# A change to a kernel

A Trainium2 kernel in Tile for eight cores. Each change is traced through the code before it is run; then its result is given, and at the end why.

## The inputs

From the reference program:

~~~python
kernel_name = 'mk_seq_postln_d1_jaxref_r4_8566f2'
~~~

The reference program's inputs, by name, type and shape, before any split over the cores:

~~~text
L0_attn_q: bfloat16 [4, 2048, 256]
L0_attn_in_proj_weight: bfloat16 [768, 256]
L0_attn_in_proj_bias: bfloat16 [768]
L0_attn_out_w: bfloat16 [256, 256]
L0_attn_out_b: bfloat16 [256]
L0_attn_rel_pe: bfloat16 [129, 16]
L0_ffn_Wr: bfloat16 [8, 256]
L0_ffn_Wqkv: bfloat16 [8, 256, 384]
L0_ffn_Wo: bfloat16 [8, 128, 256]
~~~

## The kernel

This version passes the check below. Parts that the changes do not touch are left out, as marked.

~~~python
import numpy as np
import ml_dtypes
import concourse.bass as bass
import concourse.tile as tile
from concourse import mybir
from concourse.kernels.custom_comms.mesh import (
    tile_mesh_allgather_device,
    tile_mesh_alltoall_device,
)
F32 = mybir.dt.float32
F16 = mybir.dt.float16
BF = mybir.dt.bfloat16
ACTF = mybir.ActivationFunctionType
OP = mybir.AluOpType
AX = mybir.AxisListType
GROUPS = [list(range(8))]
NB = 4
L = 2048
E = 256
PITCH = 384
# ... lines 21 to 26 left out
def _host_constants():
    bf = ml_dtypes.bfloat16
    c = {}
    c["identb"] = np.eye(128, dtype=np.float32).astype(bf)
    c["nidentb"] = (-np.eye(128, dtype=np.float32)).astype(bf)
    c["identf"] = np.eye(128, dtype=np.float32)
    c["ident64"] = np.concatenate([np.eye(64)] * 2, 0).astype(np.float16)
    c["trib"] = np.triu(np.ones((128, 128), np.float32), 1).astype(bf)
    place = np.zeros((32, 2, 128), np.float32)
    psel = np.zeros((128, 64), np.float16)
    dmask = np.zeros((32, 2), np.float32)
    col = np.zeros((128, 2), np.float32)
    for r in range(32):
        for t in range(2):
            place[r, 0, 64 * t + r] = 1.0
            place[r, 1, 64 * t + 32 + r] = 0.25
            psel[64 * t + r, 32 * t + r] = 1.0
        dmask[r, r // 16] = 0.25
    for h in range(2):
        col[64 * h + 16 : 64 * h + 32, 0] = 1.0
    col[:, 1] = np.arange(128)
    c["place"] = place
    c["psel"] = psel
    c["dmask"] = dmask
    c["cols"] = col
    c["iota256"] = np.tile(np.arange(256, dtype=np.float32), (128, 1)).astype(bf)
    inv = 1.0 / 10000.0 ** (np.arange(32, dtype=np.float64) * 2.0 / 64)
    pos = np.arange(L).reshape(16, 128).T
    ang = (pos[..., None].astype(np.float32) * inv.astype(np.float32)).astype(np.float64)
    c["rope"] = np.concatenate([np.cos(ang), np.sin(ang)], -1).astype(np.float32).astype(bf)
    i = np.arange(128)
    c["causal"] = np.where(i[:, None] >= i[None], 0.0, -1e30).astype(np.float32)
# ... lines 59 to 64 stand in the diff
    def setup(self):
        tc, nc, ins = self.tc, self.nc, self.ins
        cp = self.cp
# ... lines 68 to 87 stand in the diff
            nc.sync.dma_start(out=brow[:], in_=ib[bass.ds(pid * 32, 32), :])
# ... lines 89 to 101 stand in the diff
        self.W = cp.tile([128, 2, 96], BF, name="W")
        pv = self.psm("pv", BF)
        for j in range(2):
            for i, sec in enumerate((1, 0, 2)):
                nc.tensor.transpose(pv[:, 96 * j + 32 * i : 96 * j + 32 * i + 32], wrow[:, sec, 128 * j : 128 * j + 128], self.identb[0:32, 0:32])
        pv3 = pv[:, 0:192].rearrange("p (j c) -> p j c", j=2)
        nc.vector.tensor_copy(out=self.W[:], in_=pv3)
        nc.vector.tensor_scalar(out=self.W[:, :, 32:64], in0=pv3[:, :, 32:64], scalar1=0.25, scalar2=None, op0=OP.mult)
        drep = self.sp.tile([128, 2, 64], F32, name="drep")
        nc.vector.memset(drep[:], 0.0)
        nc.vector.tensor_tensor(
            out=drep[:, :, 0:48].rearrange("p h (b d) -> p h b d", b=3),
            in0=rel[:].unsqueeze(1).unsqueeze(1).broadcast_to([128, 2, 3, 16]),
            in1=r0b[:].unsqueeze(1).unsqueeze(1).broadcast_to([128, 2, 3, 16]),
# ... lines 116 to 122 stand in the diff
        nc.vector.tensor_tensor(out=self.T[:], in0=pt[:, 0:128], in1=th[:], op=OP.subtract)
        delta = self.sp.tile([32, 1], F32, name="delta")
# ... lines 125 to 131 stand in the diff
        nc.vector.tensor_copy(out=bfl[:], in_=brow[:])
        pw = self.psm("pw")
        for j in range(2):
            nc.tensor.matmul(pw[:, 2 * j : 2 * j + 2], wf[:, 128 * j : 128 * j + 128], dm[:, 0, 0:2], start=(j == 0), stop=True, skip_group_check=True)
        self.WC = cp.tile([128, 2, 2, 32], BF, name="WC")
        nc.vector.memset(self.WC[:], 0.0)
        pw3 = pw[:, 0:4].rearrange("p (j c) -> p j c", j=2)
        nc.vector.tensor_copy(out=self.WC[:, 0, :, 0:2], in_=pw3)
        nc.vector.tensor_tensor(out=self.WC[:, 1, :, 0:2], in0=pw3, in1=self.WC[:, 0, :, 0:2], op=OP.subtract)
        r0rep = self.sp.tile([1, 2, 64], F32, name="r0rep")
        nc.vector.memset(r0rep[:], 0.0)
        nc.vector.tensor_copy(
            out=r0rep[:, :, 0:32].rearrange("p t (h d) -> p t h d", h=2),
            in_=r0b[0:1, :].unsqueeze(1).unsqueeze(1).broadcast_to([1, 2, 2, 16]))
        r0f = r0rep[:].rearrange("p h d -> p (h d)")
        pb = self.psm("pb")
        nc.tensor.matmul(pb[:, 0:1], place[:, 0, :], bfl[:, 1:2], start=True, stop=False, skip_group_check=True)
        nc.tensor.matmul(pb[:, 0:1], place[:, 1, :], bfl[:, 0:1], start=False, stop=False, skip_group_check=True)
        nc.tensor.matmul(pb[:, 0:1], r0f, ones1[:, 0:1], start=False, stop=True, skip_group_check=True)
        nc.tensor.matmul(pb[:, 1:2], r0f, ones1[:, 0:1], start=False, stop=True, skip_group_check=True)
        nc.tensor.matmul(pb[:, 2:3], dm[:].rearrange("p r c -> p (r c)"), bfl[:, 0:1], start=False, stop=True, skip_group_check=True)
        bq2 = self.sp.tile([1, 2, 32], F32, name="bq2")
        nc.vector.tensor_scalar(out=bq2[:, 0, :], in0=brow2[:, 0, :], scalar1=0.25, scalar2=None, op0=OP.mult)
        nc.vector.tensor_copy(out=bq2[:, 1, :], in_=brow2[:, 2, :])
        nc.tensor.matmul(pb[:, 64:128], ones1[:], bq2[:].rearrange("p a b -> p (a b)"), start=False, stop=True, skip_group_check=True)
        self.bias = cp.tile([128, 3], F32, name="bias")
        nc.vector.tensor_copy(out=self.bias[:], in_=pb[:, 0:3])
# ... lines 159 to 168 stand in the diff
        self.KTb = [cp.tile([128, L], F16, name=f"KT{i}") for i in range(2)]
        self.QTb = [cp.tile([128, L], F16, name=f"QT{i}") for i in range(2)]
        for t in self.KTb:
            nc.gpsimd.memset(t[:], 1.0)
        for t in self.QTb:
            nc.gpsimd.memset(t[:], 0.0)
        self.VT = [cp.tile([128, 16, 2, 33], F16, name=f"VT{i}") for i in range(2)]
        for t in self.VT:
            nc.gpsimd.memset(t[:], 1.0)
        self.cc = cc
        self.load = load
# ... lines 180 to 190 stand in the diff
        self.iotap = cp.tile([128, 2], F32, name="iotap")
        nc.vector.tensor_copy(out=self.iotap[:, 0:1], in_=self.cols[:, 1:2])
        nc.vector.tensor_scalar(out=self.iotap[:, 1:2], in0=self.cols[:, 1:2], scalar1=128.0, scalar2=None, op0=OP.add)
        self.onesb = cp.tile([128, 128], BF, name="onesb")
        nc.vector.memset(self.onesb[:], 1.0)
        self.nhalf = cp.tile([128, 1], F32, name="nhalf")
        nc.vector.memset(self.nhalf[:], -0.5)
        ow = self.sp.tile([128, 2, E], BF, name="ow")
        nc.sync.dma_start(out=ow[:], in_=ins["L0_attn_out_w"].rearrange("(a p) e -> p a e", p=128))
# ... lines 200 to 206 stand in the diff
        nc.sync.dma_start(out=obr[:], in_=ins["L0_attn_out_b"][:].unsqueeze(0))
        self.obr = obr
        wr = self.sp.tile([8, E], BF, name="wr")
        nc.sync.dma_start(out=wr[:], in_=ins["L0_ffn_Wr"][:, :])
        wrf = self.sp.tile([8, E], F32, name="wrf")
        nc.vector.tensor_copy(out=wrf[:], in_=wr[:])
        pr = self.psm("pr")
        for j in range(2):
            nc.tensor.transpose(pr[:, 8 * j : 8 * j + 8], wrf[:, 128 * j : 128 * j + 128], self.identf[0:8, 0:8])
        self.WR = cp.tile([128, 2, 8], F32, name="WR")
        nc.vector.tensor_copy(out=self.WR[:], in_=pr[:, 0:16].rearrange("p (j c) -> p j c", j=2))
        sq = self.sp.tile([128, 2, 8], F32, name="sq")
        nc.vector.tensor_tensor(out=sq[:], in0=self.WR[:], in1=self.WR[:], op=OP.mult)
        onesf = self.sp.tile([128, 128], F32, name="onesf")
# ... lines 221 to 224 left out
        n8 = self.sp.tile([128, 8], F32, name="n8")
        nc.vector.tensor_tensor(out=n8[:], in0=pn[:, 0:8], in1=self.emask[:], op=OP.mult)
        n1 = self.sp.tile([128, 1], F32, name="n1")
        nc.vector.tensor_reduce(out=n1[:], in_=n8[:], op=OP.add, axis=AX.X)
        half = self.sp.tile([128, 1], F32, name="half")
        nc.vector.memset(half[:], 0.5)
        bnd = self.sp.tile([128, 1], F32, name="bnd")
        nc.gpsimd.tensor_tensor(out=bnd[:], in0=n1[:], in1=half[:], op=OP.pow)
        self.lo0 = cp.tile([128, 1], F32, name="lo0")
        nc.vector.tensor_scalar(out=self.lo0[:], in0=bnd[:], scalar1=-16.2, scalar2=-1e-6, op0=OP.mult, op1=OP.add)
        self.steps = []
        self.iw = []
        for k in range(6):
# ... lines 238 to 244 stand in the diff
        nc.vector.tensor_scalar(out=self.th0[:], in0=self.iw[0][:], scalar1=self.lo0[:], scalar2=None, op0=OP.add)
        self.wqkv = cp.tile([128, 2, 384], BF, name="wqkv")
# ... lines 247 to 269 stand in the diff
                    nc.vector.tensor_copy(out=xT[:, j, 1024 * i : 1024 * i + 1024], in_=p[:])
# ... lines 271 to 294 stand in the diff
            e1 = self.wp.tile([128, 512], F16, name="e1", tag="e1", bufs=1)
            nc.vector.tensor_tensor(out=e1[:], in0=H[:, 0:512], in1=H[:, 512:1024], op=op)
            nc.vector.tensor_tensor(out=e1[:, 0:256], in0=e1[:, 0:256], in1=e1[:, 256:512], op=op)
            nc.vector.tensor_tensor(out=e1[:, 0:128], in0=e1[:, 0:128], in1=e1[:, 128:256], op=op)
            e2 = self.wp.tile([128, 1], F32, name="e2", tag="e2")
            nc.vector.tensor_reduce(out=e2[:], in_=e1[:, 0:128], op=op, axis=AX.X)
            nc.vector.tensor_tensor(out=ext[:, i : i + 1], in0=e2[:], in1=self.bias[:, 1:2], op=OP.subtract)
# ... lines 302 to 308 stand in the diff
        for i, op in enumerate((OP.max, OP.min)):
            nc.vector.tensor_tensor(out=exb[:, i, :], in0=pe[:, 64 * i : 64 * i + 32], in1=ex2[:, i, :], op=op)
        yield
        VT = self.VT[b % 2]
        mexp = self.mexp[b % 2]
        for i in range(2):
            p = self.psm("pqv")
            for t in range(8):
                for j in range(2):
                    nc.tensor.matmul(p[:, 64 * t : 64 * t + 64], xT[:, j, 1024 * i + 128 * t : 1024 * i + 128 * t + 128], self.W[:, j, 32:96],
                                     start=(t == 0 and j == 0), stop=(j == 1), skip_group_check=True)
            qv = self.wp.tile([128, 8, 64], F32, name="qv", tag="qv", bufs=1)
            nc.vector.tensor_tensor(out=qv[:], in0=p[:].rearrange("p (t c) -> p t c", t=8), in1=self.bqv[:].unsqueeze(1).broadcast_to([128, 8, 64]), op=OP.add)
            yield
# ... lines 323 to 325 left out
            nc.vector.tensor_tensor(out=vs[:, :, :, 16:32], in0=vv, in1=vs[:, :, :, 0:16], op=OP.subtract)
            g1 = self.wp.tile([128, 8, 32], F32, name="g1", tag="g1", bufs=1)
            g2 = self.wp.tile([128, 8, 32], F32, name="g2", tag="g2", bufs=1)
            nc.vector.tensor_tensor(out=g1[:], in0=qv[:, :, 0:32], in1=exb[:, 0:1, :].broadcast_to([128, 8, 32]), op=OP.mult)
            nc.vector.tensor_tensor(out=g2[:], in0=qv[:, :, 0:32], in1=exb[:, 1:2, :].broadcast_to([128, 8, 32]), op=OP.mult)
# ... lines 331 to 333 left out
            nc.vector.tensor_scalar(out=mexp[:, 8 * i : 8 * i + 8, 2:4], in0=gm[:], scalar1=1.0, scalar2=4.5, op0=OP.add, op1=OP.max)
            yield
        p = self.psm("pq")
        for j in range(2):
            for i in range(2):
                for r in range(4):
                    nc.tensor.matmul(p[32 * r : 32 * r + 32, :], self.WC[:, i, j, :], xT[:, j, 512 * r : 512 * r + 512],
# ... lines 341 to 370 stand in the diff
                else:
                    r32 = self.wp.tile([128, 4, 128], F32, name="r32", tag="r32")
# ... lines 373 to 387 stand in the diff
        KT, QT, C = self.KT[b], self.QT[b], self.C[b]
        S = self.pst.tile([128, 2, 512], F32, name="S", tag="S")
        bound = min(max(128 * k - 64 - 512 * m, 0), 512)
        ks = slice(128 * k, 128 * k + 128)
        mms = []
        if bound > 0:
            mms.append((slice(0, bound), 64))
        if bound < 512:
            mms.append((slice(bound, 512), 62))
        for x, (sl, rows) in enumerate(mms):
            for h in range(2):
                nc.tensor.matmul(S[:, h, sl], KT[64 * h : 64 * h + rows, ks], QT[64 * h : 64 * h + rows, 512 * m + sl.start : 512 * m + sl.stop],
                                 start=(x == 0), stop=True, skip_group_check=True)
# ... lines 401 to 410 stand in the diff
        return P
    def values(self, b, m, k, P, first, last):
        nc = self.nc
        VT = self.VT[b % 2]
        if first:
            self.acc = [self.pa.tile([128, 512], F32, name=f"acc{r}", tag=f"acc{r}") for r in range(2)]
        for h in range(2):
            for qb in range(4):
                for r in range(2):
                    c0 = (qb * 2 + h) * 33
                    nc.tensor.matmul(self.acc[r][:, c0 : c0 + 33], P[64 * r : 64 * r + 64, 512 * h + 128 * qb : 512 * h + 128 * qb + 128],
                                     VT[64 * r : 64 * r + 64, k, h, :], start=(first and h == 0 and qb == 0), stop=True, skip_group_check=True)
        if not last:
# ... lines 424 to 430 left out
        nc.vector.tensor_tensor(out=t1[:].rearrange("p a b c -> p (a b c)"), in0=self.acc[1][:, 0:264], in1=t0[:], op=OP.add)
        rl = self.wp.tile([128, 4, 2, 1], F32, name="rl", tag="rl")
        nc.vector.reciprocal(out=rl[:], in_=t1[:, :, :, 32:33])
        nc.vector.tensor_tensor(out=t1[:, :, :, 0:16], in0=t1[:, :, :, 0:16], in1=t1[:, :, :, 16:32], op=OP.add)
        so = 4 * (m % 2)
        nc.vector.tensor_tensor(out=osend[:, so : so + 4, :].rearrange("p a (h d) -> p a h d", h=2), in0=t1[:, :, :, 0:16],
                                in1=rl[:].broadcast_to([128, 4, 2, 16]), op=OP.mult)
    def main(self):
        pend = []
        for b in range(NB):
            n = 0
            for m in range(4):
                bandk = [k for k in range(16) if 4 * m - 1 <= k <= 4 * m + 4]
                order = [k for k in range(16) if k not in bandk] + bandk
                for i, k in enumerate(order):
# ... lines 446 to 452 left out
                    pend.append((b, m, k, P, i == 0, i == 15))
                    yield b, n, done
# ... lines 455 to 457 left out
    def layernorm(self, y, out):
# ... lines 459 to 464 left out
        nc.vector.tensor_scalar(out=ve[:], in0=mv[:, 1:2], scalar1=1e-5, scalar2=None, op0=OP.add)
        rs = wp.tile([128, 1], F32, name="bnrs", tag="bnrs")
        nc.gpsimd.tensor_tensor(out=rs[:], in0=ve[:], in1=self.nhalf[:], op=OP.pow)
        nc.vector.tensor_scalar(out=out, in0=y, scalar1=mv[:, 0:1], scalar2=rs[:], op0=OP.subtract, op1=OP.mult)
    def post_x(self, b, a):
        nc, tc, fp, wp = self.nc, self.tc, self.fp, self.wp
        orecv = fp.tile([128, 8, 32], F32, name="orecv", tag="orecv")
        tile_mesh_alltoall_device(tc, orecv[:], self.osend[b, a][:], replica_groups=GROUPS)
        x0 = fp.tile([128, E], BF, name="x0", tag="x0")
        src = self.ins["L0_attn_q"][b].rearrange("(r p) e -> r p e", p=128)
        nc.sync.dma_start(out=x0[:], in_=src[bass.ds(self.pid + 8 * a, 1)].rearrange("o p e -> (o p) e"))
        for _ in range(DELAY):
# ... lines 477 to 483 stand in the diff
        nc.vector.tensor_tensor(out=ol[:], in0=p[:, 0:256], in1=oh[:], op=OP.subtract)
        yield
        p = self.psm("pj")
        for i, o in enumerate((oh, ol)):
            for j in range(2):
                nc.tensor.matmul(p[:, 0:256], o[:, 128 * j : 128 * j + 128], self.OW[:, j, :], start=(i == 0 and j == 0), stop=False)
        nc.tensor.matmul(p[:, 0:256], self.onesb[0:1, :], self.obr[:], start=False, stop=True)
        y = wp.tile([128, E], F32, name="y", tag="y")
        nc.vector.tensor_tensor(out=y[:], in0=p[:, 0:256], in1=x0[:], op=OP.add)
        x = fp.tile([128, E], F32, name="xown", tag="xown", bufs=4)
        self.layernorm(y[:], x[:])
        self.xown[b, a] = x
# ... lines 496 to 502 stand in the diff
        nc.vector.tensor_copy(out=snd[:, 0:128].bitcast(BF), in_=x[:])
        yield
        p = self.psm("plg")
        for j in range(2):
            nc.tensor.matmul(p[:, 0:8], xf[:, 128 * j : 128 * j + 128], self.WR[:, j, :], start=(j == 0), stop=(j == 1))
        nc.vector.tensor_copy(out=snd[:, 128:136], in_=p[:, 0:8])
        xall = fp.tile([128, 8, 136], F32, name="xall", tag="xall")
        tile_mesh_allgather_device(tc, xall[:], snd[:], "R p f -> S p R f", replica_groups=GROUPS)
        self.xall[b, a] = xall
        for _ in range(DELAY if a else 1):
            yield
    def post_f(self, b):
        nc, tc, fp, wp = self.nc, self.tc, self.fp, self.wp
        xall = [self.xall[b, a] for a in range(2)]
        last = b == NB - 1
        lg = wp.tile([128, 16, 8], F32, name="lg", tag="lg")
        for a in range(2):
            nc.vector.tensor_tensor(out=lg[:, 8 * a : 8 * a + 8, :], in0=xall[a][:, :, 128:136],
                                    in1=self.emask[:].unsqueeze(1).broadcast_to([128, 8, 8]), op=OP.mult)
        v = wp.tile([128, 16], F32, name="v", tag="v")
        nc.vector.tensor_reduce(out=v[:], in_=lg[:], op=OP.add, axis=AX.X)
        lo, th = self.lo0, self.th0
        for k in range(6):
            ge = wp.tile([128, 15, 16], F32, name="ge", tag="ge")
            nc.vector.tensor_tensor(out=ge[:], in0=v[:].unsqueeze(1).broadcast_to([128, 15, 16]), in1=th[:].unsqueeze(2).broadcast_to([128, 15, 16]), op=OP.is_ge)
            ct = wp.tile([128, 15], BF, name="ct", tag="ct")
            with nc.allow_low_precision(reason="counts up to 16 are exact"):
                nc.vector.tensor_reduce(out=ct[:], in_=ge[:], op=OP.add, axis=AX.X)
            yield
            yield
            p = self.psm("pct")
            nc.tensor.matmul(p[:, 0:15], self.onesb[:], ct[:], start=True, stop=True)
            if k < 5:
                nxt = wp.tile([128, 15], F32, name="nxt", tag="nxt")
                nc.vector.tensor_scalar(out=nxt[:], in0=self.iw[k + 1][:], scalar1=lo[:], scalar2=None, op0=OP.add)
            ok = wp.tile([128, 15], F32, name="ok", tag="ok")
            n = wp.tile([128, 1], F32, name="nok", tag="nok")
            nc.vector.tensor_scalar(out=ok[:], in0=p[:, 0:15], scalar1=256.0, scalar2=0.0, op0=OP.is_ge, op1=OP.add, accum_out=n[:])
            if k < 5:
                th = wp.tile([128, 15], F32, name="thr", tag="thr")
                nc.vector.scalar_tensor_tensor(out=th[:], in0=n[:].broadcast_to([128, 15]), scalar=self.steps[k][:], in1=nxt[:], op0=OP.mult, op1=OP.add)
            lo2 = wp.tile([128, 1], F32, name="lo", tag="lo")
            nc.vector.scalar_tensor_tensor(out=lo2[:], in0=n[:], scalar=self.steps[k][:], in1=lo[:], op0=OP.mult, op1=OP.add)
            lo = lo2
        sel = wp.tile([128, 16], BF, name="sel", tag="sel")
        nc.vector.tensor_scalar(out=sel[:], in0=v[:], scalar1=lo[:], scalar2=None, op0=OP.is_ge)
        inc = wp.tile([128, 16], F32, name="inc", tag="inc")
        nc.vector.tensor_tensor_scan(out=inc[:], data0=self.onesf16[:], data1=sel[:], initial=0.0, op0=OP.mult, op1=OP.add)
        exc = wp.tile([128, 16], BF, name="exc", tag="exc")
# ... lines 552 to 558 stand in the diff
        nc.vector.tensor_scalar(out=sl[:], in0=sl[:], scalar1=-1.0, scalar2=None, op0=OP.add)
        slb = fp.tile([128, 8, 2], BF, name="slb", tag="slb")
        nc.vector.tensor_copy(out=slb[:], in_=sl[:].rearrange("p (a r) -> p r a", a=2))
        slr = fp.tile([128, 8, 2], BF, name="slr", tag="slr")
        tile_mesh_alltoall_device(tc, slr[:], slb[:], replica_groups=GROUPS)
        yield
        rg = wp.tile([128, 16, 2], BF, name="rg", tag="rg")
        nc.vector.tensor_copy(out=rg[:, :, 0], in_=v[:])
# ... lines 567 to 573 stand in the diff
            for _ in range(4):
                yield
        p = self.psm("pxg")
        for q in range(16):
            for j in range(2):
                nc.tensor.matmul(p[:, 256 * j : 256 * j + 256], xall[q // 8][:, q % 8, 64 * j : 64 * j + 64].bitcast(BF), Sel[:, q, :],
                                 start=(q == 0 and j == 0), stop=(q == 15), skip_group_check=True)
            if q % 4 == 3 and q < 15 and not last:
                yield
        XgT = fp.tile([128, 2, 256], BF, name="XgT", tag="XgT")
        nc.vector.tensor_copy(out=XgT[:], in_=p[:].rearrange("p (j c) -> p j c", j=2))
        yield
        p = self.psm("prg")
        first = True
        for s in range(2):
            for q in range(16):
                nc.tensor.matmul(p[:, 128 * s : 128 * s + 64], Sel[:, q, 128 * s : 128 * s + 128], self.rope[:, q, :], start=first, stop=True, skip_group_check=True)
                first = False
                nc.tensor.matmul(p[:, 128 * s + 64 : 128 * s + 66], Sel[:, q, 128 * s : 128 * s + 128], rg[:, q, :], start=False, stop=True, skip_group_check=True)
        cs = wp.tile([128, 2, 66], F32, name="cs", tag="cs")
        nc.vector.tensor_copy(out=cs[:], in_=p[:, 0:256].rearrange("p (s c) -> p s c", s=2)[:, :, 0:66])
        yield
        ga = wp.tile([128, 2], F32, name="ga", tag="ga")
        nc.vector.tensor_tensor(out=ga[:], in0=cs[:, :, 64], in1=cs[:, :, 65], op=OP.add)
        nc.vector.tensor_scalar(out=ga[:], in0=ga[:], scalar1=-1.0, scalar2=80.0, op0=OP.mult, op1=OP.min)
        ge2 = wp.tile([128, 2], F32, name="ge2", tag="ge2")
        nc.scalar.activation(out=ge2[:], in_=ga[:], func=ACTF.Exp)
        nc.vector.tensor_scalar(out=ge2[:], in0=ge2[:], scalar1=1.0, scalar2=None, op0=OP.add)
        QK = fp.tile([128, 2, 2, 128], BF, name="QK", tag="QK")
        V = fp.tile([128, 2, 128], BF, name="V", tag="V")
        for s in range(2):
# ... lines 605 to 607 left out
            qk = p[:, 0:256].rearrange("p (x d) -> p x d", x=2)
            tc1 = wp.tile([128, 2, 2, 32], F32, name="tc1", tag="tc1")
            ts1 = wp.tile([128, 2, 2, 32], F32, name="ts1", tag="ts1")
            rot = qk[:, :, 0:64].rearrange("p x (g d) -> p x g d", g=2)
            cosb = cs[:, s, 0:32].unsqueeze(1).unsqueeze(1).broadcast_to([128, 2, 2, 32])
            sinb = cs[:, s, 32:64].unsqueeze(1).unsqueeze(1).broadcast_to([128, 2, 2, 32])
            nc.vector.tensor_tensor(out=tc1[:], in0=rot, in1=cosb, op=OP.mult)
            nc.vector.tensor_tensor(out=ts1[:], in0=rot, in1=sinb, op=OP.mult)
            nc.vector.tensor_tensor(out=QK[:, s, :, 0:32], in0=tc1[:, :, 0, :], in1=ts1[:, :, 1, :], op=OP.subtract)
            nc.vector.tensor_tensor(out=QK[:, s, :, 32:64], in0=tc1[:, :, 1, :], in1=ts1[:, :, 0, :], op=OP.add)
            nc.vector.tensor_copy(out=QK[:, s, :, 64:128], in_=qk[:, :, 64:128])
            nc.vector.tensor_copy(out=V[:, s, :], in_=p[:, 256:384])
            yield
        selT = fp.tile([128, 2, 2, 8, 128], BF, name="selT", tag="big")
# ... lines 622 to 628 stand in the diff
            yield
# ... lines 630 to 636 stand in the diff
        p = self.psm("psc")
# ... lines 638 to 646 stand in the diff
        sc = 1.0 / float(np.sqrt(128.0))
        nc.vector.tensor_scalar(out=mx[:], in0=mx[:], scalar1=-sc, scalar2=None, op0=OP.mult)
        yield
        pr = wp.tile([128, 384], F32, name="pr", tag="pr", bufs=1)
        rsum = wp.tile([128, 2], F32, name="rsum", tag="rsum")
        nc.scalar.activation(out=pr[:, 0:128], in_=sm[:, 0:128], func=ACTF.Exp, bias=mx[:, 0:1], scale=sc, accum_out=rsum[:, 0:1])
        nc.scalar.activation(out=pr[:, 128:384], in_=sm[:, 128:384], func=ACTF.Exp, bias=mx[:, 1:2], scale=sc, accum_out=rsum[:, 1:2])
        nc.vector.tensor_tensor(out=rsum[:], in0=rsum[:], in1=ge2[:], op=OP.mult)
        nc.vector.reciprocal(out=rsum[:], in_=rsum[:])
        pb = wp.tile([128, 384], BF, name="pb", tag="pb")
        nc.vector.tensor_scalar(out=pb[:, 0:128], in0=pr[:, 0:128], scalar1=rsum[:, 0:1], scalar2=None, op0=OP.mult)
        nc.vector.tensor_scalar(out=pb[:, 128:384], in0=pr[:, 128:384], scalar1=rsum[:, 1:2], scalar2=None, op0=OP.mult)
# ... lines 659 to 665 stand in the diff
        p = self.psm("pav")
        nc.tensor.matmul(p[:, 0:256], V[:, 0, :], pT[:, 0:256], start=True, stop=False, skip_group_check=True)
        nc.tensor.matmul(p[:, 128:256], V[:, 1, :], pT[:, 256:384], start=False, stop=True, skip_group_check=True)
        avT = wp.tile([128, 256], BF, name="avT", tag="avT")
        nc.vector.tensor_copy(out=avT[:], in_=p[:, 0:256])
        yield
        p = self.psm("pxp")
        for s in range(2):
            nc.tensor.matmul(p[:, 256 * s : 256 * s + 256], avT[:, 128 * s : 128 * s + 128], self.wo[:], start=(s == 0), stop=True, skip_group_check=True)
# ... lines 675 to 677 left out
        tile_mesh_allgather_device(tc, xpa[:], xp[:], "R p f -> S p R f", replica_groups=GROUPS)
        yield
        for _ in range(DELAY):
            yield
        for a in range(2):
            p = self.psm("pfin")
            for e in range(8):
                for s in range(2):
                    if e == 4 and s == 0 and not last:
                        yield
                    nc.tensor.matmul(p[:, 0:256], selT[:, s, a, e, :], xpa[:, e, 256 * s : 256 * s + 256], start=(e == 0 and s == 0), stop=(e == 7 and s == 1))
            y = wp.tile([128, E], F32, name="y", tag="y")
            nc.vector.tensor_tensor(out=y[:], in0=p[:, 0:256], in1=self.xown[b, a][:], op=OP.add)
            fin = fp.tile([128, E], BF, name="fin", tag="fin")
            self.layernorm(y[:], fin[:])
            fall = fp.tile([128, 8, E], BF, name="fall", tag="fall", bufs=1)
            tile_mesh_allgather_device(tc, fall[:], fin[:], "R p f -> S p R f", replica_groups=GROUPS)
            nc.sync.dma_start(out=self.out[b, 1024 * a : 1024 * a + 1024].rearrange("(r p) e -> p r e", p=128), in_=fall[:])
            yield
def _drain(*gens):
    for g in gens:
        for _ in g:
            pass
def kernel(tc, ins, outs):
    nc = tc.nc
    k = K(tc, ins, outs[0])
    PS = bass.MemoryType.PSUM
    with tc.tile_pool(name="cp", bufs=1) as k.cp, tc.tile_pool(name="ap", bufs=2) as k.ap, tc.tile_pool(
        name="wp", bufs=2
    ) as k.wp, tc.tile_pool(name="fp", bufs=2) as k.fp, tc.tile_pool(
        name="pst", bufs=2, space=PS
    ) as k.pst, tc.tile_pool(name="pa", bufs=1, space=PS) as k.pa, tc.tile_pool(name="pm", bufs=2, space=PS) as k.pm:
        k.KT, k.QT, k.C, k.osend, k.xown, k.xall = {}, {}, {}, {}, {}, {}
        with tc.tile_pool(name="sp", bufs=1) as k.sp:
# ... lines 712 to 714 left out
            k.onesf16 = k.cp.tile([128, 16], F32, name="onesf16")
            nc.vector.memset(k.onesf16[:], 1.0)
        with tc.tile_pool(name="pp", bufs=5, reuse_waits="tile") as k.pp:
# ... lines 718 to 720 left out
            with tc.manual_schedule(engines=engines):
                for b, n, done in k.main():
# ... lines 723 to 725 left out
                    if done is not None and done[1] % 2 == 1:
                        posts.append(k.post_x(done[0], done[1] // 2))
                        if done[1] == 3:
                            posts.append(k.post_f(done[0]))
                    while posts and next(posts[0], posts) is posts:
# ... lines 731 to 735 left out
~~~

## The check

Each version is built for the chip and then run in the instruction-level simulator with its race detector on. The run must end, and the outputs must be finite and agree with the reference within bounds. A version can fail by a data race, a semaphore race, a deadlock, NaN or inf, wrong values, a read of memory that it has not written, or a refusal by the build. The simulator fills memory that was never written with NaN and refuses most reads of bytes that still belong to an earlier tile. Tile gives a tile its slot at its first write; tiles of one tag take their slots in the order in which the code first writes them, while other ready work may be reordered; a deadlock over slots is found when the kernel is built.

## Change 1, to the kernel above

~~~diff
--- before.py
+++ after.py
@@ -59,6 +59,12 @@
     c["eye8"] = np.eye(8, dtype=np.float32)
     c["iota15"] = np.tile(np.arange(1, 16, dtype=np.float32), (128, 1))
     return c
+PACKS = {
+    "a32": (F32, ("identf", "cols", "place", "dmask")),
+    "a16": (BF, ("identb", "nidentb", "psel", "ident64")),
+    "b32": (F32, ("causal", "iota15")),
+    "b16": (BF, ("trib", "iota256", "rope")),
+}
 class K:
     def __init__(self, tc, ins, out):
         self.tc, self.nc, self.ins, self.out = tc, tc.nc, ins, out
@@ -68,20 +74,40 @@
         cc = _host_constants()
         self.pid = nc.sync.partition_id()
         pid = self.pid
-        def load(name, dt, pool=cp):
-            a = cc[name]
-            t = pool.tile(list(a.shape), dt, name="c_" + name)
-            d = nc.inline_tensor(a, name="cst_" + name)
-            nc.sync.dma_start(out=t[:], in_=d[tuple(slice(None) for _ in a.shape)])
-            return t
+        self.const = {}
+        def load(pack, eng):
+            dt, names = PACKS[pack]
+            cols = []
+            for name in names:
+                a = cc[name]
+                a = a.reshape(a.shape[0], -1)
+                a = a if dt is F32 else a.view(ml_dtypes.bfloat16)
+                full = np.zeros((128, a.shape[1]), a.dtype)
+                full[: a.shape[0]] = a
+                cols.append(full)
+            whole = np.ascontiguousarray(np.concatenate(cols, 1))
+            t = cp.tile(list(whole.shape), dt, name="c_" + pack)
+            eng.dma_start(out=t[:], in_=nc.inline_tensor(whole, name="cst_" + pack)[:, :])
+            o = 0
+            for name, a in zip(names, cols):
+                self.const[name] = t[:, o : o + a.shape[1]]
+                o += a.shape[1]
+        self.xt0 = self.load_x(0)
+        load("a16", nc.scalar)
+        load("a32", nc.scalar)
+        con = self.const
+        self.identb, self.nidentb = con["identb"], con["nidentb"]
+        self.psel, self.ident64 = con["psel"].bitcast(F16), con["ident64"].bitcast(F16)
+        self.identf, self.cols = con["identf"], con["cols"]
+        place = con["place"][0:32, :].rearrange("p (a c) -> p a c", a=2)
+        dmask = con["dmask"][0:32, :]
         wrow = self.sp.tile([32, 3, E], BF, name="wrow")
         ip = ins["L0_attn_in_proj_weight"].rearrange("(s r) e -> r s e", s=3)
         nc.sync.dma_start(out=wrow[:], in_=ip[bass.ds(pid * 32, 32), :, :])
-        self.identb = load("identb", BF)
         rel = self.sp.tile([128, 16], BF, name="rel")
-        nc.sync.dma_start(out=rel[:], in_=ins["L0_attn_rel_pe"][1:129, :])
+        nc.scalar.dma_start(out=rel[:], in_=ins["L0_attn_rel_pe"][1:129, :])
         r0b = self.sp.tile([128, 16], BF, name="r0b")
-        nc.sync.dma_start(out=r0b[:], in_=ins["L0_attn_rel_pe"][0:1, :].broadcast_to([128, 16]))
+        nc.scalar.dma_start(out=r0b[:], in_=ins["L0_attn_rel_pe"][0:1, :].broadcast_to([128, 16]))
         brow = self.sp.tile([32, 3], BF, name="brow")
         ib = ins["L0_attn_in_proj_bias"].rearrange("(s r) -> r s", s=3)
         with nc.allow_non_contiguous_dma(reason="small"):
@@ -89,13 +115,6 @@
         brow2 = self.sp.tile([1, 3, 32], BF, name="brow2")
         ib2 = ins["L0_attn_in_proj_bias"].rearrange("(s r) -> s r", s=3)
         nc.sync.dma_start(out=brow2[:], in_=ib2[:, bass.ds(pid * 32, 32)].unsqueeze(0))
-        self.identf = load("identf", F32)
-        self.cols = load("cols", F32)
-        place = load("place", F32, self.sp)
-        dmask = load("dmask", F32, self.sp)
-        self.psel = load("psel", F16)
-        self.nidentb = load("nidentb", BF)
-        self.ident64 = load("ident64", F16)
         maskk = self.cols[:, 0:1]
         ones1 = self.sp.tile([1, 128], F32, name="ones1")
         nc.vector.memset(ones1[:], 1.0)
@@ -116,7 +135,7 @@
             op=OP.subtract,
         )
         pt = self.psm("tab")
-        nc.tensor.transpose(pt[:, 0:128], drep[:].rearrange("p h d -> p (h d)"), self.identf[:])
+        nc.tensor.transpose(pt[:, 0:128], drep[:].rearrange("p h d -> p (h d)"), self.identf)
         th = self.sp.tile([128, 128], F16, name="th")
         self.T = cp.tile([128, 128], F16, name="T")
         nc.vector.tensor_scalar(out=th[:], in0=pt[:, 0:128], scalar1=maskk, scalar2=None, op0=OP.mult)
@@ -125,7 +144,7 @@
         nc.vector.tensor_copy(out=delta[:], in_=pt[0:32, 127:128])
         dm = self.sp.tile([32, 4, 32], F32, name="dm")
         nc.vector.memset(dm[:], 0.0)
-        nc.vector.tensor_scalar(out=dm[:, :, 0:2], in0=dmask[:].unsqueeze(1).broadcast_to([32, 4, 2]), scalar1=delta[:], scalar2=None, op0=OP.mult)
+        nc.vector.tensor_scalar(out=dm[:, :, 0:2], in0=dmask.unsqueeze(1).broadcast_to([32, 4, 2]), scalar1=delta[:], scalar2=None, op0=OP.mult)
         wf = self.sp.tile([32, E], F32, name="wf")
         nc.vector.tensor_copy(out=wf[:], in_=wrow[:, 0, :])
         bfl = self.sp.tile([32, 3], F32, name="bfl")
@@ -159,10 +178,11 @@
         self.bqv = cp.tile([128, 64], F32, name="bqv")
         nc.vector.tensor_copy(out=self.bqv[:], in_=pb[:, 64:128])
         self.band = nc.dram_tensor("band", [4 * L * PITCH], F16)
-        self.rr = [[cp.tile([128, 4, 384], F16, name=f"rr{s}{h}") for h in range(2)] for s in range(2)]
-        for t in self.rr[0] + self.rr[1]:
-            nc.gpsimd.memset(t[:, :, 0:128], 0.0)
-        self.dq = 0
+        self.qk = nc.dram_tensor("qk", [2 * 64 * L], F16)
+        self.aux = nc.dram_tensor("aux", [128 * 1024], F16)
+        self.rr = [cp.tile([128, 2, 4, 384], F16, name=f"rr{h}") for h in range(2)]
+        for t in self.rr:
+            nc.gpsimd.memset(t[:, :, :, 0:128], 0.0)
         self.mexp = [cp.tile([128, 16, 32], BF, name=f"mexp{i}") for i in range(2)]
         for t in self.mexp:
             nc.gpsimd.memset(t[:], 0.0)
@@ -180,11 +200,11 @@
     def setup2(self):
         nc, ins, cp, load = self.nc, self.ins, self.cp, self.load
         pid = self.pid
-        self.trib = load("trib", BF)
-        self.iota = load("iota256", BF)
-        self.rope = load("rope", BF)
-        self.causal = load("causal", F32)
-        self.iota15 = load("iota15", F32)
+        load("b32", nc.sync)
+        load("b16", nc.sync)
+        con = self.const
+        self.trib, self.iota, self.causal, self.iota15 = con["trib"], con["iota256"], con["causal"], con["iota15"]
+        self.rope = con["rope"].rearrange("p (t c) -> p t c", t=16)
         e8 = nc.inline_tensor(self.cc["eye8"], name="cst_eye8")
         self.emask = cp.tile([128, 8], F32, name="emask")
         nc.sync.dma_start(out=self.emask[:], in_=e8[bass.ds(pid, 1), :].broadcast_to([128, 8]))
@@ -200,7 +220,7 @@
         pt = self.psm("pow", BF)
         for a in range(2):
             for j in range(2):
-                nc.tensor.transpose(pt[:, 256 * j + 128 * a : 256 * j + 128 * a + 128], ow[:, a, 128 * j : 128 * j + 128], self.identb[:])
+                nc.tensor.transpose(pt[:, 256 * j + 128 * a : 256 * j + 128 * a + 128], ow[:, a, 128 * j : 128 * j + 128], self.identb)
         self.OW = cp.tile([128, 2, E], F16, name="OW")
         nc.vector.tensor_copy(out=self.OW[:], in_=pt[:, 0:512].rearrange("p (j c) -> p j c", j=2))
         obr = cp.tile([1, E], BF, name="obr")
@@ -238,7 +258,7 @@
             s = cp.tile([128, 1], F32, name=f"step{k}")
             nc.vector.tensor_scalar(out=s[:], in0=self.lo0[:], scalar1=-2.0 / 16 ** (k + 1), scalar2=None, op0=OP.mult)
             iw = cp.tile([128, 15], F32, name=f"iw{k}")
-            nc.vector.tensor_scalar(out=iw[:], in0=self.iota15[:], scalar1=s[:], scalar2=None, op0=OP.mult)
+            nc.vector.tensor_scalar(out=iw[:], in0=self.iota15, scalar1=s[:], scalar2=None, op0=OP.mult)
             self.steps.append(s)
             self.iw.append(iw)
         self.th0 = cp.tile([128, 15], F32, name="th0")
@@ -247,23 +267,24 @@
         nc.sync.dma_start(out=self.wqkv[:], in_=ins["L0_ffn_Wqkv"][0].rearrange("(j p) c -> p j c", p=128))
         self.wo = cp.tile([128, E], BF, name="wo")
         nc.sync.dma_start(out=self.wo[:], in_=ins["L0_ffn_Wo"][0])
-    def deng(self):
-        return self.nc.sync
     def psm(self, name, dt=F32):
         return self.pm.tile([128, 512 if dt is F32 else 1024], dt, name=name, tag="misc")
+    def load_x(self, b):
+        xt = self.ap.tile([128, 16, E], BF, name="xtok", tag="xtok", bufs=1)
+        for i in range(2):
+            self.nc.sync.dma_start(out=xt[:, 8 * i : 8 * i + 8, :],
+                                   in_=self.ins["L0_attn_q"][b, 1024 * i : 1024 * i + 1024].rearrange("(t p) e -> p t e", p=128))
+        return xt
     def prep(self, b):
         nc, tc, ap = self.nc, self.tc, self.ap
-        xt = ap.tile([128, 16, E], BF, name="xtok", tag="xtok", bufs=1)
-        for i in range(2):
-            nc.sync.dma_start(out=xt[:, 8 * i : 8 * i + 8, :],
-                              in_=self.ins["L0_attn_q"][b, 1024 * i : 1024 * i + 1024].rearrange("(t p) e -> p t e", p=128))
+        xt = self.load_x(b) if b else self.xt0
         yield
         xT = ap.tile([128, 2, L], BF, name="xT", tag="xT", bufs=1)
         for i in range(2):
             for j in range(2):
                 p = self.psm("ptr", BF)
                 for t in range(8):
-                    nc.tensor.transpose(p[:, 128 * t : 128 * t + 128], xt[:, 8 * i + t, 128 * j : 128 * j + 128], self.identb[:])
+                    nc.tensor.transpose(p[:, 128 * t : 128 * t + 128], xt[:, 8 * i + t, 128 * j : 128 * j + 128], self.identb)
                 if b and j:
                     nc.scalar.copy(out=xT[:, j, 1024 * i : 1024 * i + 1024], in_=p[:])
                 else:
@@ -271,24 +292,24 @@
                 yield
         KT, QT = self.KTb[b % 2], self.QTb[b % 2]
         self.KT[b], self.QT[b] = KT, QT
-        H = ap.tile([128, 1024], F16, name="H", tag="H", bufs=1)
-        Lo = ap.tile([128, 1024], F16, name="Lo", tag="Lo", bufs=1)
+        HL = ap.tile([128, 2, 1024], F16, name="HL", tag="HL", bufs=1)
+        H = HL[:, 0, :]
         for g in range(2):
             p = self.psm("pk")
             for j in range(2):
                 for t in range(2):
-                    nc.tensor.matmul(p[64 * t : 64 * t + 64, :], self.W[:, j, 0:64], xT[:, j, 1024 * t + 512 * g : 1024 * t + 512 * g + 512],
+                    nc.tensor.matmul(p[64 * t : 64 * t + 64, :], self.W[:, j, 0:64], xT[:, j, 1024 * g + 512 * t : 1024 * g + 512 * t + 512],
                                      start=(j == 0), stop=(j == 1), skip_group_check=True)
             sl = slice(512 * g, 512 * g + 512)
-            nc.vector.tensor_scalar(out=H[:, sl], in0=p[:], scalar1=self.bias[:, 0:1], scalar2=None, op0=OP.add)
-            nc.vector.scalar_tensor_tensor(out=Lo[:, sl], in0=p[:], scalar=self.bias[:, 0:1], in1=H[:, sl], op0=OP.add, op1=OP.subtract)
-            yield
-        for dst, r0, parts in ((KT, 0, (H, Lo, H)), (QT, 32, (H, H, Lo))):
+            nc.vector.tensor_scalar(out=HL[:, 0, sl], in0=p[:], scalar1=self.bias[:, 0:1], scalar2=None, op0=OP.add)
+            nc.vector.scalar_tensor_tensor(out=HL[:, 1, sl], in0=p[:], scalar=self.bias[:, 0:1], in1=HL[:, 0, sl], op0=OP.add, op1=OP.subtract)
             for t in range(2):
-                for h in range(2):
-                    for blk in range(3):
-                        self.deng().dma_start(out=dst[64 * h + 16 * blk : 64 * h + 16 * blk + 16, 1024 * t : 1024 * t + 1024],
-                                          in_=parts[blk][64 * t + r0 + 16 * h : 64 * t + r0 + 16 * h + 16, :])
+                nc.sync.dma_start(out=bass.AP(self.qk, 1024 * g + 512 * t, [[L, 64], [64 * L, 2], [1, 512]]), in_=HL[64 * t : 64 * t + 64, :, sl])
+            yield
+        for dst, r0, parts in ((KT, 0, (0, 1, 0)), (QT, 32, (0, 0, 1))):
+            for blk in range(3):
+                nc.sync.dma_start(out=dst[:].rearrange("(h s r) c -> h s r c", h=2, s=4)[:, blk],
+                                  in_=bass.AP(self.qk, (64 * parts[blk] + r0) * L, [[16 * L, 2], [L, 16], [1, L]]))
         yield
         ext = self.wp.tile([128, 2], F16, name="ext", tag="ext")
         for i, op in enumerate((OP.max, OP.min)):
@@ -302,7 +323,7 @@
             yield
         pe = self.psm("pe")
         for i in range(2):
-            nc.tensor.matmul(pe[:, 64 * i : 64 * i + 64], ext[:, i : i + 1].broadcast_to([128, 128]), self.psel[:], start=(i == 0), stop=True, skip_group_check=True)
+            nc.tensor.matmul(pe[:, 64 * i : 64 * i + 64], ext[:, i : i + 1].broadcast_to([128, 128]), self.psel, start=(i == 0), stop=True, skip_group_check=True)
         ex2 = self.wp.tile([128, 2, 32], F32, name="ex2", tag="ex2")
         nc.vector.tensor_copy(out=ex2[:], in_=pe[:, 0:128].rearrange("p (a t c) -> p a t c", a=2, t=2)[:, :, 1, :])
         exb = self.wp.tile([128, 2, 32], F32, name="exb", tag="exb")
@@ -341,30 +362,29 @@
                                      start=(i == 0 and j == 0), stop=False, skip_group_check=True)
         for t in range(4):
             for r in range(4):
-                nc.tensor.matmul(p[32 * r : 32 * r + 32, 128 * t : 128 * t + 128], mexp[:, 4 * r + t, :], self.nidentb[:], start=False, stop=True, skip_group_check=True)
-        AH = ap.tile([128, 512], F16, name="AH", tag="AH", bufs=1)
-        AL = ap.tile([128, 512], F16, name="AL", tag="AL", bufs=1)
-        nc.vector.tensor_scalar(out=AH[:], in0=p[:], scalar1=self.bias[:, 2:3], scalar2=None, op0=OP.add)
-        nc.vector.scalar_tensor_tensor(out=AL[:], in0=p[:], scalar=self.bias[:, 2:3], in1=AH[:], op0=OP.add, op1=OP.subtract)
-        for h in range(2):
-            for row, src, o in ((48, AH, 2), (62, AH, 0), (63, AL, 0)):
-                for r in range(4):
-                    self.deng().dma_start(out=QT[64 * h + row : 64 * h + row + 1, 512 * r : 512 * r + 512], in_=src[32 * r + o + h : 32 * r + o + h + 1, :])
+                nc.tensor.matmul(p[32 * r : 32 * r + 32, 128 * t : 128 * t + 128], mexp[:, 4 * r + t, :], self.nidentb, start=False, stop=True, skip_group_check=True)
+        A = ap.tile([128, 2, 512], F16, name="A", tag="A", bufs=1)
+        nc.vector.tensor_scalar(out=A[:, 0, :], in0=p[:], scalar1=self.bias[:, 2:3], scalar2=None, op0=OP.add)
+        nc.vector.scalar_tensor_tensor(out=A[:, 1, :], in0=p[:], scalar=self.bias[:, 2:3], in1=A[:, 0, :], op0=OP.add, op1=OP.subtract)
+        nc.sync.dma_start(out=bass.AP(self.aux, 0, [[1024, 128], [512, 2], [1, 512]]), in_=A[:])
+        for row, x, hl in ((48, 2, 0), (62, 0, 0), (63, 0, 1)):
+            nc.sync.dma_start(out=QT[:].rearrange("(h r) (g c) -> h r g c", h=2, g=4)[:, row],
+                              in_=bass.AP(self.aux, x * 1024 + hl * 512, [[1024, 2], [32 * 1024, 4], [1, 512]]))
         yield
         band = self.band
-        self.C[b] = [[ap.tile([128, 8, 256], F16, name=f"C{s}", tag=f"C{s}", bufs=5) for s in range(2)] for m in range(4)]
+        self.C[b] = [ap.tile([128, 2, 8, 320], F16, name="C", tag="C", bufs=4) for m in range(4)]
         w0 = 0 if b == 0 else 128
         for m in range(4):
             C = self.C[b][m]
             for h in range(2):
-                rr = [self.rr[s][h] for s in range(2)]
+                rr = self.rr[h]
                 p = self.psm("prr")
                 for t in range(4):
                     tt = 4 * m + t
                     nc.tensor.matmul(p[:, 128 * t : 128 * t + 128], QT[64 * h : 64 * h + 48, 128 * tt : 128 * tt + 128], self.T[64 * h : 64 * h + 48, :],
                                      start=(t == 0), stop=True, skip_group_check=True)
                 pv = p[:].rearrange("p (t c) -> p t c", t=4)
-                hi, lo = (rr[s][:, :, 128:256] for s in range(2))
+                hi, lo = (rr[:, s, :, 128:256] for s in range(2))
                 if b == 0:
                     nc.vector.tensor_copy(out=hi, in_=pv)
                     nc.vector.tensor_tensor(out=lo, in0=pv, in1=hi, op=OP.subtract)
@@ -373,15 +393,15 @@
                     nc.scalar.copy(out=r32[:], in_=pv)
                     nc.gpsimd.tensor_copy(out=hi, in_=r32[:])
                     nc.gpsimd.tensor_tensor(out=lo, in0=r32[:], in1=hi, op=OP.subtract)
+                    yield
                 yield
                 for s in range(2):
-                    nc.vector.tensor_copy(out=rr[s][:, :, 256:384], in_=rr[s][:, :, 255:256].broadcast_to([128, 4, 128]))
-                    base = (2 * h + s) * L * PITCH + 4 * m * 128 * PITCH
-                    nc.sync.dma_start(out=bass.AP(band, base + w0, [[PITCH, 128], [128 * PITCH, 4], [1, 384 - w0]]), in_=rr[s][:, :, w0:384])
-                    for par, off in ((0, 63), (1, 127)):
-                        nc.sync.dma_start(
-                            out=C[s][64 * h : 64 * h + 64, par:8:2, :],
-                            in_=bass.AP(band, base + 64 * PITCH * par + off, [[PITCH - 1, 64], [128 * PITCH, 4], [1, 256]]))
+                    nc.vector.tensor_copy(out=rr[:, s, :, 256:384], in_=rr[:, s, :, 255:256].broadcast_to([128, 4, 128]))
+                base = (4 * h + m) * 1024 * PITCH
+                nc.sync.dma_start(out=bass.AP(band, base + w0, [[PITCH, 128], [128 * PITCH, 8], [1, 384 - w0]]),
+                                  in_=rr[:, :, :, w0:384].rearrange("p s t c -> p (s t) c"))
+                nc.sync.dma_start(out=C[64 * h : 64 * h + 64].rearrange("p s t c -> p (s t) c"),
+                                  in_=bass.AP(band, base + 63, [[PITCH - 1, 64], [64 * PITCH, 16], [1, 320]]))
                 yield
     def scores(self, b, m, k):
         nc = self.nc
@@ -401,10 +421,10 @@
         for t in range(2 * k - 1, 2 * k + 3):
             if not (8 * m <= t < 8 * m + 8):
                 continue
-            w0 = 128 * (k - (t // 2 - 1 if t % 2 == 0 else (t - 1) // 2))
+            w0 = 128 * k - 64 * t + 128
             for s in range(2):
                 for h in range(2):
-                    nc.tensor.matmul(S[:, h, 64 * (t - 8 * m) : 64 * (t - 8 * m) + 64], C[m][s][64 * h : 64 * h + 64, t - 8 * m, w0 : w0 + 128],
+                    nc.tensor.matmul(S[:, h, 64 * (t - 8 * m) : 64 * (t - 8 * m) + 64], C[m][64 * h : 64 * h + 64, s, t - 8 * m, w0 : w0 + 128],
                                      self.ident64[64 * h : 64 * h + 64, :], start=False, stop=True, skip_group_check=True)
         P = self.pp.tile([128, 1024], F16, name="P", tag="P")
         nc.scalar.activation(out=P[:], in_=S[:].rearrange("p h q -> p (h q)"), func=ACTF.Exp)
@@ -477,7 +497,7 @@
             yield
         p = self.psm("po")
         for j in range(2):
-            nc.tensor.transpose(p[:, 128 * j : 128 * j + 128], orecv[:, 4 * j : 4 * j + 4, :].rearrange("p r c -> p (r c)"), self.identf[:])
+            nc.tensor.transpose(p[:, 128 * j : 128 * j + 128], orecv[:, 4 * j : 4 * j + 4, :].rearrange("p r c -> p (r c)"), self.identf)
         oh = wp.tile([128, 256], F16, name="oh", tag="oh")
         ol = wp.tile([128, 256], F16, name="ol", tag="ol")
         nc.vector.tensor_copy(out=oh[:], in_=p[:, 0:256])
@@ -496,7 +516,7 @@
         yield
         p = self.psm("pxt")
         for j in range(2):
-            nc.tensor.transpose(p[:, 128 * j : 128 * j + 128], x[:, 128 * j : 128 * j + 128], self.identf[:])
+            nc.tensor.transpose(p[:, 128 * j : 128 * j + 128], x[:, 128 * j : 128 * j + 128], self.identf)
         xf = wp.tile([128, 256], F32, name="xf", tag="xf")
         nc.vector.tensor_copy(out=xf[:], in_=p[:, 0:256])
         snd = fp.tile([128, 136], F32, name="xsend", tag="xsend")
@@ -552,7 +572,7 @@
         nc.vector.tensor_tensor(out=exc[:], in0=inc[:], in1=sel[:], op=OP.subtract)
         yield
         p = self.psm("psl")
-        nc.tensor.matmul(p[:, 0:16], self.trib[:], sel[:], start=True, stop=False)
+        nc.tensor.matmul(p[:, 0:16], self.trib, sel[:], start=True, stop=False)
         nc.tensor.matmul(p[:, 0:16], self.onesb[:], exc[:], start=False, stop=True)
         sl = wp.tile([128, 16], F32, name="sl", tag="sl")
         nc.vector.scalar_tensor_tensor(out=sl[:], in0=p[:, 0:16], scalar=1.0, in1=sel[:], op0=OP.add, op1=OP.mult)
@@ -567,7 +587,7 @@
         nc.vector.tensor_tensor(out=rg[:, :, 1], in0=v[:], in1=rg[:, :, 0], op=OP.subtract)
         Sel = fp.tile([128, 16, 256], BF, name="Sel", tag="big")
         for q in range(16):
-            (nc.vector if last or q % 2 else nc.gpsimd).tensor_scalar(out=Sel[:, q, :], in0=self.iota[:], scalar1=sl[:, q : q + 1], scalar2=None, op0=OP.is_equal)
+            (nc.vector if last or q % 2 else nc.gpsimd).tensor_scalar(out=Sel[:, q, :], in0=self.iota, scalar1=sl[:, q : q + 1], scalar2=None, op0=OP.is_equal)
             if q % 4 == 3 and not last:
                 yield
         if not last:
@@ -622,7 +642,7 @@
         for a in range(2):
             p = self.psm("psr", BF)
             for e in range(8):
-                nc.tensor.transpose(p[:, 128 * e : 128 * e + 128], slr[:, e, a : a + 1].broadcast_to([128, 128]), self.identb[:])
+                nc.tensor.transpose(p[:, 128 * e : 128 * e + 128], slr[:, e, a : a + 1].broadcast_to([128, 128]), self.identb)
             for s in range(2):
                 nc.vector.tensor_scalar(out=selT[:, s, a, :, :], in0=p[:].rearrange("p (e t) -> p e t", e=8),
                                         scalar1=self.iotap[:, s : s + 1], scalar2=None, op0=OP.is_equal)
@@ -630,7 +650,7 @@
         p = self.psm("pqt", BF)
         for x in range(2):
             for s in range(2):
-                nc.tensor.transpose(p[:, 256 * x + 128 * s : 256 * x + 128 * s + 128], QK[:, s, x, :], self.identb[:])
+                nc.tensor.transpose(p[:, 256 * x + 128 * s : 256 * x + 128 * s + 128], QK[:, s, x, :], self.identb)
         QKT = fp.tile([128, 2, 256], BF, name="QKT", tag="QKT")
         nc.vector.tensor_copy(out=QKT[:], in_=p[:, 0:512].rearrange("p (x c) -> p x c", x=2))
         yield
@@ -638,9 +658,9 @@
         nc.tensor.matmul(p[:, 0:128], QKT[:, 0, 0:128], QKT[:, 1, 0:128], start=True, stop=True, skip_group_check=True)
         nc.tensor.matmul(p[:, 128:384], QKT[:, 0, 128:256], QKT[:, 1, :], start=False, stop=True, skip_group_check=True)
         sm = wp.tile([128, 384], F32, name="sm", tag="sm", bufs=1)
-        nc.vector.tensor_tensor(out=sm[:, 0:128], in0=p[:, 0:128], in1=self.causal[:], op=OP.add)
+        nc.vector.tensor_tensor(out=sm[:, 0:128], in0=p[:, 0:128], in1=self.causal, op=OP.add)
         nc.vector.tensor_copy(out=sm[:, 128:256], in_=p[:, 128:256])
-        nc.vector.tensor_tensor(out=sm[:, 256:384], in0=p[:, 256:384], in1=self.causal[:], op=OP.add)
+        nc.vector.tensor_tensor(out=sm[:, 256:384], in0=p[:, 256:384], in1=self.causal, op=OP.add)
         mx = wp.tile([128, 2], F32, name="mx", tag="mx")
         nc.vector.tensor_reduce(out=mx[:, 0:1], in_=sm[:, 0:128], op=OP.max, axis=AX.X)
         nc.vector.tensor_reduce(out=mx[:, 1:2], in_=sm[:, 128:384], op=OP.max, axis=AX.X)
@@ -659,7 +679,7 @@
         yield
         p = self.psm("ppt", BF)
         for i in range(3):
-            nc.tensor.transpose(p[:, 128 * i : 128 * i + 128], pb[:, 128 * i : 128 * i + 128], self.identb[:])
+            nc.tensor.transpose(p[:, 128 * i : 128 * i + 128], pb[:, 128 * i : 128 * i + 128], self.identb)
         pT = wp.tile([128, 384], BF, name="pT", tag="pT")
         nc.vector.tensor_copy(out=pT[:], in_=p[:, 0:384])
         yield
~~~

### Trace

1. The hunks, in order.
- `PACKS` and `load(pack, eng)`: four packed constant tiles in `cp`, sliced into `self.const`. `place` and `dmask` move from `sp` to `cp`. Some loads go to the ACT queue, and `xt0` is loaded early.
- `self.identf[:]` and similar become bare APs in all users.
- `rr` becomes two tiles `[128,2,4,384]`. New DRAM tensors `qk` and `aux` appear.
- `H`/`Lo` become `HL[128,2,1024]`, with a new column order and a round trip through `qk` into `KT`/`QT`.
- `AH`/`AL` become `A`, with a round trip through `aux`.
- `C` becomes `[128,2,8,320]`, one tag, `bufs=4`. The band layout and `w0` change, and one `yield` is added for b > 0.

2. Packed constants.
- a32 is 128+2+256+2 = 388 fp32 columns. a16 is 128+128+64+64 = 384. b32 is 128+15 = 143. b16 is 128+256+1024 = 1408.
- `place` flattens to 32×256, is padded to 128 rows, and returns through `con["place"][0:32, :].rearrange("p (a c) -> p a c", a=2)`. The fp16 arrays are viewed as bf16 and bitcast back to F16, so the bits are unchanged.
- `full = np.zeros(...)` writes every padded row, so no NaN row is left.
- `rope` is `[128,16,64]` and returns as `t=16`. Each name is set before its first printed use. This closes.

3. Early `xt0`: is the pool open, and is there a second allocation? `k.ap` is entered before `sp`, and `xt = self.load_x(b) if b else self.xt0` uses the tile once. The tag has one buffer, and the b = 1 load needs only the transposes of b = 0 to finish. No fault.

4. Space.
- C before: 2 tags × 5 × 4096 = 40960 B. After: 4 × 10240 = 40960 B.
- rr: 4 × 3072 against 2 × 6144, both 12288. `HL` and `A` equal their predecessors.
- Growth is about 1 KiB, from `place` and `dmask` staying in `cp`. The total cannot be formed from the printed lines.

5. `HL` and the extremes.
- At g = 0, t = 1 the matmul takes xT columns 512..1023 into partitions 64..127. The store offset is 512 with `[[L, 64], [64 * L, 2], [1, 512]]`, and the source is `[64,2,512]`. At g = 1, t = 1 the offset is 1536, ending at 2047.
- The largest index is 63·2048 + 64·2048 + 2047 = 262143, the last of 2·64·2048 elements.
- The max/min fold runs over all columns of both t halves, which still cover all 2048 tokens. It closes.

6. The load from `qk`.
- `dst[:].rearrange("(h s r) c -> h s r c", h=2, s=4)[:, blk]` has shape [2,16,2048]. For `KT` and `blk = 1` it starts at partition 16.
- The DRAM side is `[[16 * L, 2], [L, 16], [1, L]]` at `(64 * parts[blk] + r0) * L`. That gives rows r0 + 16h + r, hl = 1, which matches the old `64 * t + r0 + 16 * h` in intent.
- The SBUF side is dim 0 = h stepping 64 partitions, dim 1 = r stepping one whole partition, then 2048 elements. Is a second partition-stepping dim addressed as meant?
- The Trainium skill's page on DMA bandwidth and descriptors says that an SBUF-side DMA pattern whose non-leading dim steps whole partitions builds and runs, but the partition comes from dim 0 only. Later steps are applied inside that partition's row, so data lands in unrelated bytes. The exemption named is a destination walked through a DGE shape register, and no such register appears in these lines.
- By that rule, for h = 0, blk = 0, row r of K goes to partition 0 at r·4096 bytes past the start of `KT`. The rows reach 15·4096 = 61440 bytes beyond the start and cover other tiles in partition 0 (partition 64 for h = 1).
- Partitions 1..15 and 65..79 of `KT` then keep the 1.0 from `nc.gpsimd.memset(t[:], 1.0)`, and the same `QT` rows keep 0.0. Scores from `KT[64 * h : 64 * h + rows, ks]` would be finite and wrong.
- The old code sliced 16 consecutive partitions per DMA, so it did not meet the rule. A simulator that indexes the pattern flat would not show the error.

7. The `aux` trip.
- `A` is stored as `[[1024, 128], [512, 2], [1, 512]]`. The reads start at x·1024 + hl·512 with steps 1024 (h) and 32·1024 (r). The old source row 32r + o + h corresponds, with o = 2, 0, 0.
- The destination `[:, row]` has h in dim 0 (64 partitions), then g and c inside the row. Only dim 0 steps partitions, so this one is legal.

8. Band addresses.
- The base is (4h + m)·1024·384, and the largest end is 8192·384, the size of `band`.
- The write puts (s,t) in blocks of 128 rows. The read takes 16 blocks of 64 rows, so s = 1 starts at row 512 on both sides.
- Column = 63 − i + c. The minimum is 0 at i = 63, and the maximum is 382 at i = 0, c = 319, within 384.
- For b > 0 columns 0..127 are not rewritten. The same bases received them as zeros at b = 0.

9. `w0 = 128 * k - 64 * t + 128`.
- t = 2k−1: 192, so the band offset is 63 + 192 = 255, where the old was 127 + 128.
- t = 2k: 128, as before. t = 2k+1: 64, so 127, the old value. t = 2k+2: 0.
- The largest slice ends at 320. Equal results.

10. Slots of `C`.
- With four buffers C[b+1][m] needs C[b][m] released, where five let it wait on C[b][m−1]. C[b][3] is last read at the end of batch b.
- The pacing of `prep` inside `tc.manual_schedule`, and the engines listed there, are left out. A cycle can be neither shown nor excluded.

11. Ordering of the new DRAM trips: `band` already used a written-then-read `bass.AP` on the same queue, and Tile derives the waits from access history. `qk` and `aux` are used in the same form, and nothing printed bypasses the tracking.

12. Weighing. Constants, band geometry, `w0` and `aux` hold up. The `KT`/`QT` load breaks a stated addressing rule on every batch and every schedule; the slot question is only possible. The forecast is wrong values from misplaced K and Q rows, held moderately because a flat-indexing simulator would hide it.

Verdict before the run: it gives wrong values (chance of passing: 46 in 100).

### Result

The version read memory that it had not written, or went out of bounds.

~~~text
concourse.bass_interp.WorkerFailure: Worker process crashed during simulation: 1 (exit code 1), 2 (exit code 1), 3 (exit code 1), 4 (exit code 1), 5 (exit code 1), 6 (exit code 1), 7 (exit code 1), 8 (exit code 1)
Worker 1 raised ValueError: KT0_199: access pattern [[131072, 2], [1, 32768]] at element offset 0, with 2-byte elements, spans bytes [0, 65536) of each partition, counted from the tensor's first byte there, but the tensor's bytes there are [0, 4096). On trn2 a run past the end does not wrap into the next partition: it lands on whatever is allocated after the tensor in the same one. Keep the access inside the tensor, or allocate one tensor that covers the whole range
(The other workers' errors are in this exception's `raised`, and on stderr.)
~~~

## Trying a fix

Step 6 found this fault. Worker 1 names KT0_199: 131072 is h's 64 partitions of 2048 elements, 32768 is r's 16 rows folded into one run, so 65536 bytes meet a 4096-byte row. One DMA per h leaves only r stepping partitions, for KT and QT alike.

~~~diff
--- before.py
+++ after.py
@@ -309,6 +309,7 @@
         for dst, r0, parts in ((KT, 0, (0, 1, 0)), (QT, 32, (0, 0, 1))):
             for blk in range(3):
-                nc.sync.dma_start(out=dst[:].rearrange("(h s r) c -> h s r c", h=2, s=4)[:, blk],
-                                  in_=bass.AP(self.qk, (64 * parts[blk] + r0) * L, [[16 * L, 2], [L, 16], [1, L]]))
+                for h in range(2):
+                    nc.sync.dma_start(out=dst[64 * h + 16 * blk : 64 * h + 16 * blk + 16, :],
+                                      in_=bass.AP(self.qk, (64 * parts[blk] + r0 + 16 * h) * L, [[L, 16], [1, L]]))
         yield
         ext = self.wp.tile([128, 2], F16, name="ext", tag="ext")
~~~

Each destination is now 16 consecutive partitions with a 4096-byte run, and the source row 64 * parts[blk] + r0 + 16 * h keeps the mapping. The QT rows filled from aux step partitions only in dim 0, so they stay legal. The loads rise from 6 to 12 per batch, without new space. The build already accepted the slots of C; what may still show is a race or wrong value in the aux or band trips, whose printed arithmetic closes. Chance of passing: 83 in 100.

The patched version passed the check.

The run confirms that the split load is accepted and that every output agrees with the reference; the patched version was not run on a chip. The patch cures the fault. It gives up one part of the change, the merging of both h into one DMA: 12 loads from `qk` per batch in place of 6. The round trips through `qk` and `aux` and the new band layout stay. No other printed SBUF pattern makes the same slip, and no hunk was tested alone.

## Why change 1 failed

The deciding rule stands on the Trainium skill's page on DMA bandwidth and descriptors: in an SBUF-side pattern the partition comes from dim 0 alone, and later dims run along that same partition. Before the change each DMA that filled these rows of `KT` and `QT` took a plain slice of 16 consecutive partitions, so only dim 0 stepped partitions.

A chip would be harmed too: the page reports, measured on trn2, that such a pattern runs and reaches whatever is allocated after the tensor in the partition.

The trace in hindsight. The cause was reached in step 6; the predicted kind of failure went wrong there and in step 12. Step 6 found rows that "cover other tiles", which is already an access past the tensor. It then left open, unchecked, how the simulator would treat it: "A simulator that indexes the pattern flat would not show the error." The run shows a bounds refusal, which comes before any value is compared, although the printed check does not name a bounds check on a DMA's write.

Step 10 left a possible slot cycle in `C` open. The patched version keeps `bufs=4` and passes, so it is no failure there. Step 11 leaned on `band` having the same form, which is weak support, though the patched version keeps those trips as well. The counts in steps 4, 5, 8 and 9 hold on recount.

To carry over. When several per-block SBUF DMAs are merged into one rearranged pattern, check that only dim 0 steps partitions (a destination walked through a DGE shape register is exempt), and compare the bytes the remaining dims span with the tensor's bytes per partition. If they exceed it and fold into one run, as r's 16 rows did here, forecast an out-of-bounds refusal before wrong values.
